# A change to a kernel

A Trainium2 kernel in Tile. Each change is traced through the code before it is run; then its result is given, and at the end why.

## The inputs

From the reference program:

~~~python
kernel_name = 'mk_perceiver_d2_seqx_r4_8e91da'
~~~

The reference program's inputs, by name, type and shape:

~~~text
x: float32 [32, 64, 256]
ctx_1024: float32 [32, 1601, 256]
mask_BxS2_ik0: int32 [32, 1601]
L0_xattn_wq: float32 [256, 256]
L0_xattn_bq: float32 [256]
L0_xattn_wk: float32 [256, 256]
L0_xattn_bk: float32 [256]
L0_xattn_wv: float32 [256, 256]
L0_xattn_bv: float32 [256]
L0_xattn_wo: float32 [256, 256]
L0_xattn_bo: float32 [256]
L0_attn_basis_q: float32 [32, 256]
L0_attn_phase_q: float32 [256, 32]
L0_attn_amp_q: float32 [256, 32]
L0_attn_basis_k: float32 [32, 256]
L0_attn_phase_k: float32 [256, 32]
L0_attn_amp_k: float32 [256, 32]
L0_attn_basis_v: float32 [32, 256]
L0_attn_phase_v: float32 [256, 32]
L0_attn_amp_v: float32 [256, 32]
L0_attn_basis_o: float32 [32, 256]
L0_attn_phase_o: float32 [256, 32]
L0_attn_amp_o: float32 [256, 32]
L0_ffn_Wg: float32 [256, 1]
L0_ffn_Wq: float32 [256, 256]
L0_ffn_Wk: float32 [256, 256]
L0_ffn_Wv: float32 [256, 256]
L0_ffn_Wo: float32 [256, 256]
L1_xattn_q_w: float32 [256, 256]
L1_xattn_q_b: float32 [256]
L1_xattn_k_w: float32 [256, 256]
L1_xattn_k_b: float32 [256]
L1_xattn_v_w: float32 [256, 256]
L1_xattn_v_b: float32 [256]
L1_attn_ln_gamma: float32 [256]
L1_attn_ln_beta: float32 [256]
L1_attn_w_qkv: float32 [256, 3072]
L1_attn_w_out: float32 [1024, 256]
L1_attn_log_temp: float32 [1]
L1_ffn_Wq: float32 [256, 512]
L1_ffn_bq: float32 [512]
L1_ffn_bn_gamma: float32 [64]
L1_ffn_bn_beta: float32 [64]
L1_ffn_sub_key0: float32 [32, 32]
L1_ffn_sub_key1: float32 [32, 32]
L1_ffn_expert_down: float32 [256, 256]
L1_ffn_expert_up: float32 [256, 256]
~~~

## The kernel

This version passes the check below. Parts that the changes do not touch are left out, as marked.

~~~python
import math
from contextlib import ExitStack
import concourse.bass as bass
import concourse.tile as tile
from concourse import bass_isa, mybir
from concourse._compat import with_exitstack
from concourse.masks import make_identity
F32 = mybir.dt.float32
F32R = mybir.dt.float32r
BF16 = mybir.dt.bfloat16
I32 = mybir.dt.int32
AF = mybir.ActivationFunctionType
ALU = mybir.AluOpType
AX = mybir.AxisListType
PSUM = bass.MemoryType.PSUM
DRAM = bass.MemoryType.DRAM
P = 128
NB, NQ, D = 32, 64, 256
NT = NB * NQ // P
NTOK = NB * NQ
NG = NB // 4
NK = 1601
NCH = (NK + P - 1) // P
NKP = NCH * P
NKE = NK + 1
KEYGROUPS = [(0, 3), (3, 3), (6, 3), (9, 2), (11, 2)]
KG = 3 * P
NATGROUPS = [(0, 401), (401, 400), (801, 400), (1201, 400)]
PARTS = (0, 0, 0, 1, 1, 2)
QPARTS = (0, 1, 2, 0, 1, 0)
NH = 32
INNER = 1024
MAGIC = 12582912.0
NEG = -1.0e30
class Kernel:
    def __init__(self, ctx, tc, ins, out):
# ... lines 37 to 39 left out
        self.const = ctx.enter_context(tc.tile_pool(name="const", bufs=1))
        self.X = self.const.tile([P, NT, D], F32, tag="X", name="X")
        self.ident = self.const.tile([P, P], F32, tag="ident", name="ident")
        make_identity(nc, self.ident)
        self.identb = self.const.tile([P, P], BF16, tag="identb", name="identb")
        nc.vector.tensor_copy(self.identb, self.ident)
        self.mhalf = self.const.tile([P, NT], F32, tag="mhalf", name="mhalf")
        nc.gpsimd.memset(self.mhalf, -0.5)
        self.sc = ctx.enter_context(tc.tile_pool(name="sa1_sc", bufs=1))
        keep = ctx.enter_context(tc.tile_pool(name="keep", bufs=1, space=DRAM))
        self.hd = keep.tile([P, NT, D], F32, tag="hd", name="hd")
        self.wid = keep.tile([2, P, 3 * INNER], BF16, tag="wid", name="wid")
        self.wod = keep.tile([P, 8, D], BF16, tag="wod", name="wod")
        self.mh = self.const.tile([P, NT], F32, tag="mh", name="mh")
    def evac(self, dst, src):
        self.flip ^= 1
        if self.flip:
            self.nc.scalar.copy(dst, src)
        else:
            self.nc.vector.tensor_copy(dst, src)
    def load_natural(self, dst, src):
        self.nc.sync.dma_start(dst, src.rearrange("(n p) m -> p n m", p=P))
    def load_cols(self, pool, src, n, name):
        t = pool.tile([P, n], F32, tag=name, name=name)
        with self.nc.allow_non_contiguous_dma(reason="a bias, once"):
            self.nc.sync.dma_start(t, src.rearrange("(n p) -> p n", p=P))
        return t
    def load_row(self, pool, src, n, name):
        t = pool.tile([P, n], F32, tag=name, name=name)
        self.nc.sync.dma_start(t, src.unsqueeze(0).to_broadcast([P, n]))
        return t
    def load_weight(self, pool, name):
        w = pool.tile([P, 2, D], F32, tag=name, name=name)
        self.load_natural(w, self.ins[name])
        return w
    def load_weight_T(self, pool, ps, name):
        raw = pool.tile([P, 2, D], F32, tag="wraw", name=f"raw_{name}", bufs=2)
        self.load_natural(raw, self.ins[name])
        w = pool.tile([P, 2, D], F32, tag=name, name=name)
        for ic in range(2):
            tp = ps.tile([P, 512], F32, tag="mm", name=f"tp_{name}_{ic}")
            for oc in range(2):
                self.nc.tensor.transpose(
                    tp[:, oc * P : (oc + 1) * P], raw[:, oc, ic * P : (ic + 1) * P], self.ident
                )
            self.evac(w[:, ic, :], tp[:, :D])
        return w
    def inv_sqrt(self, pool, var, eps, name):
        nc = self.nc
        shape = list(var.shape)
        v = pool.tile(shape, F32, tag="isq_v", name=f"{name}_v")
        y = pool.tile(shape, F32, tag="isq_y", name=f"{name}_y")
        t = pool.tile(shape, F32, tag="isq_t", name=f"{name}_t")
# ... lines 93 to 100 left out
    def norm_stats(self, pool, src, name):
        nc = self.nc
        st = pool.tile([P, NT, 6], F32, tag="ln_st", name=f"{name}_st")
        mv = pool.tile([P, NT, 2], F32, tag="ln_mv", name=f"{name}_mv")
        for t in range(NT):
            nc.vector.bn_stats(st[:, t, :], src[:, t, :])
            nc.vector.bn_aggr(mv[:, t, :], st[:, t, :])
        return mv, self.inv_sqrt(pool, mv[:, :, 1], 1e-5, name)
    def layernorm_T(self, pool, ps, dst, name):
        nc = self.nc
        mv, rstd = self.norm_stats(pool, self.X, name)
        for g in range(4):
            xn = pool.tile([P, 4, D], F32, tag="ln_xn", name=f"{name}_xn{g}", bufs=2)
# ... lines 114 to 119 left out
            for cc in range(2):
                tp = ps.tile([P, 512], F32, tag="mm", name=f"{name}_tp{g}_{cc}")
# ... lines 122 to 126 left out
    def project(self, ps, w, xT, col, n, name):
        t = ps.tile([P, 512], F32, tag="mm", name=name)
        for cc in range(2):
            self.nc.tensor.matmul(
                t[:, :n], w[:, cc, col : col + P], xT[:, cc, :], start=(cc == 0), stop=(cc == 1)
            )
        return t
    def rsqrt(self, pool, var, eps, name):
        nc = self.nc
        shape = list(var.shape)
        v = pool.tile(shape, F32, tag="rq_v", name=f"{name}_v")
        y = pool.tile(shape, F32, tag="rq_y", name=f"{name}_y")
        t = pool.tile(shape, F32, tag="rq_t", name=f"{name}_t")
# ... lines 140 to 146 left out
    def split_fp32r(self, pool, src, name, tag):
        nc = self.nc
        hi = pool.tile(list(src.shape), F32R, tag=f"{tag}_hi", name=f"{name}_hi")
        lo = pool.tile(list(src.shape), F32R, tag=f"{tag}_lo", name=f"{name}_lo")
        nc.vector.tensor_copy(hi, src)
        nc.vector.tensor_tensor(lo, src, hi.bitcast(F32), ALU.subtract)
        return hi, lo
    def cosine(self, pool, dst, ph, name, tags):
# ... lines 155 to 159 left out
        n = pool.tile(shape, F32, tag=tags[0], name=f"{name}_n")
        r = pool.tile(shape, F32, tag=tags[1], name=f"{name}_r")
# ... lines 162 to 169 left out
    WNAMES = (
# ... lines 171 to 173 left out
    def load_x(self, t, n):
        xin = self.ins["x"].rearrange("b q d -> (b q) d").rearrange("(t p) d -> p t d", p=P)
        self.nc.sync.dma_start(self.X[:, t : t + n, :], xin[:, t : t + n, :])
    def biases(self, wp, n, which):
        b = self.WNAMES[n][3]
        got = []
        for x in which:
            full = self.ins[b % x if n else b + x]
            if x == "v":
                got.append(self.load_row(wp, full, D, f"b{x}{n}"))
            else:
                got.append(self.load_cols(wp, full, 2, f"b{x}{n}"))
        return got
    def stream_setup(self, wp, bg, bank):
# ... lines 188 to 193 left out
        self.wT = wp.tile([P, D], F32, tag="wT", name="wT")
        self.woT = wp.tile([NH, D], F32, tag="woT", name="woT")
        self.basT = wp.tile([P, 2, P], F32, tag="basT", name="basT")
        ph = bg.tile([P, 2, 4 * NH], F32, tag="kz", name="ph")
        am = bg.tile([P, 2, 4 * NH], F32, tag="pT", name="am")
        bas = bg.tile([P, D], F32, tag="kT", name="bas")
# ... lines 200 to 207 left out
        self.own = wp.tile([P, 8], F32, tag="own", name="own")
# ... lines 209 to 211 left out
        self.blk = wp.tile([P, P], F32, tag="blk", name="blk")
# ... lines 213 to 215 left out
        self.blkb = wp.tile([P, P], BF16, tag="blkb", name="blkb")
        nc.vector.tensor_copy(self.blkb, self.blk)
        yield
        self.eye = wp.tile([P, NQ], F32, tag="eye", name="eye")
        nc.vector.tensor_tensor(self.eye, self.ident[:, :64], self.ident[:, 64:], ALU.add)
        tri = bg.tile([P, P], F32, tag="oT", name="tri")
# ... lines 222 to 226 left out
        self.tri = wp.tile([P, NQ], F32, tag="tri", name="tri64")
# ... lines 228 to 230 left out
        self.v2 = wp.tile([P, 4, 8, 32], F32, tag="v2", name="v2")
        nc.gpsimd.memset(self.v2, 0.0)
        nc.gpsimd.memset(self.v2[:, :, :, 16:17], 1.0)
        w = bg.tile([P, 2, 4 * NH], F32, tag="e", name="w_holo")
# ... lines 235 to 239 left out
        for oc in range(2):
# ... lines 241 to 244 left out
        for oc in range(2):
# ... lines 246 to 258 left out
        for c0 in (0, half):
            n = min(half, NK - c0)
            mi = bg.tile([NB, half], I32, tag="kz", name=f"mi{c0}")
# ... lines 262 to 264 left out
            mf = bg.tile([NB, half], BF16, tag="pT", name=f"mf{c0}")
# ... lines 266 to 268 left out
    def temperature(self):
        nc, sc = self.nc, self.sc
        lt = sc.tile([P, 1], F32, tag="lt", name="sa1_lt")
# ... lines 272 to 276 left out
        tr = sc.tile([P, 1], F32, tag="tr", name="sa1_tr")
        tg = sc.tile([P, 1], F32, tag="tg", name="sa1_tg")
# ... lines 279 to 286 left out
    def affine_grids(self, bg):
        nc = self.nc
        self.gb = []
        for i, x in enumerate(("gamma", "beta")):
# ... lines 291 to 296 left out
            m = self.sc.tile([P, 1], F32, tag="gb_m", name=f"sa1_{x}_m")
# ... lines 298 to 300 left out
            t = bg.tile([P, D], F32, tag="sp", name=f"sa1_{x}_t")
# ... lines 302 to 306 left out
    def weight_pieces(self, which):
        if which == "L1_attn_w_qkv":
            return [
                (self.ins[which][i * P : (i + 1) * P, c : c + 256], self.wid[i, :, c : c + 256])
                for i in range(2) for c in range(0, 3 * INNER, 256)
            ]
        return [
            (
                self.ins[which][i * P : (i + 1) * P, :], self.wod[:, i, :]
            )
            for i in range(8)
        ]
    def weight_max(self, bg, which, got):
        nc = self.nc
        for i, (src, _) in enumerate(self.weight_pieces(which)):
            shape = [P] + list(src.shape)[1:]
            w = bg.tile(shape, F32, tag="sp", name=f"{which}_a{i}")
# ... lines 324 to 331 left out
    def weight_grid(self, which, got):
        m = self.all_max(self.sc, got, f"{which}_am")
        yield
        self.wscale[which] = self.grid(self.sc, m, f"{which}_g")
        yield
    def weight_round(self, bg, which):
        nc = self.nc
        for i, (src, dst) in enumerate(self.weight_pieces(which)):
            shape = [P] + list(src.shape)[1:]
            w = bg.tile(shape, F32, tag="sp", name=f"{which}_b{i}")
# ... lines 342 to 344 left out
            r = bg.tile(shape, BF16, tag="spr", name=f"{which}_r{i}")
# ... lines 346 to 350 left out
    def twice_normed(self, small, bg, t):
        nc = self.nc
        h = bg.tile([P, D], F32, tag="sp", name=f"sa1_h{t}")
        for i, src in enumerate((self.X[:, t, :], h)):
            name = f"sa1_n{i}_{t}"
            st = small.tile([P, 2, 6], F32, tag="st", name=f"{name}_st")
            mv = small.tile([P, 2, 2], F32, tag="mv", name=f"{name}_mv")
# ... lines 358 to 371 left out
    def stream(self):
        nc, tc, ins = self.nc, self.tc, self.ins
        with ExitStack() as ctx:
            def pool(tag, bufs=1, **kw):
                return ctx.enter_context(tc.tile_pool(name=f"st_{tag}", bufs=bufs, **kw))
# ... lines 377 to 389 left out
            ps_t = pool("pst", 2, space=PSUM)
            ps_m = pool("psm", 2, space=PSUM)
            ps_a = pool("psa", 1, space=PSUM)
            ctx.enter_context(tc.manual_schedule())
            self.rows = dram.tile([NB, 3, NKP], BF16, tag="rows", name="rows")
            self.wscale = {}
            acc = ps_a.tile([P, 8, NQ], F32, tag="acc", name="acc")
            nc.vector.memset(acc, 0.0)
            def layer(b):
                return b // NB
            def nrows(b):
                return (96, 98) if layer(b) == 0 else (97, 99)
            def bank(name):
                return ps_m.tile([P, 512], F32, tag="mm", name=name)
            def normed(g, name):
                x = self.X[:, 2 * g : 2 * g + 2, :]
                st = small.tile([P, 2, 6], F32, tag="st", name=f"{name}_st{g}")
                mv = small.tile([P, 2, 2], F32, tag="mv", name=f"{name}_mv{g}")
                for t in range(2):
                    nc.vector.bn_stats(st[:, t, :], x[:, t, :])
                    nc.vector.bn_aggr(mv[:, t, :], st[:, t, :])
                rstd = self.rsqrt(small, mv[:, :, 1], 1e-5, f"{name}_rs{g}")
                yield
                xn = bg.tile([P, 2, D], F32, tag="xn", name=f"{name}_xn{g}")
                for t in range(2):
                    nc.vector.tensor_scalar(
                        xn[:, t, :], x[:, t, :], mv[:, t, 0:1], rstd[:, t : t + 1],
                        ALU.subtract, ALU.mult,
                    )
                yield
                tp = bank(f"{name}_xt{g}")
                for cc in range(2):
                    for t in range(2):
                        nc.tensor.transpose(
                            tp[:, (2 * cc + t) * P : (2 * cc + t + 1) * P],
                            xn[:, t, cc * P : (cc + 1) * P], self.ident,
                        )
                xT = bg.tile([P, 2, 2 * P], F32, tag="xT", name=f"{name}_xT{g}")
                nc.scalar.copy(xT, tp.rearrange("p (c n) -> p c n", c=2))
                yield
                return xT
            def project(dst, w, xT, name):
                t = bank(name).rearrange("p (c n) -> p c n", c=2)
                for oc in range(2):
                    for cc in range(2):
                        nc.tensor.matmul(
                            t[:, oc, :], w[:, cc, oc * P : (oc + 1) * P], xT[:, cc, :],
                            start=(cc == 0), stop=(cc == 1),
                        )
                return t
            qsts = {}
            def queries(n, g):
                name = f"xa{n}"
                if g == 0 and n == 1:
                    self.load_natural(self.wq, ins[self.WNAMES[n][0]])
                xT = yield from normed(g, name)
                qp = project(None, self.wq, xT, f"{name}_qp{g}")
                qf = bg.tile([P, 2, 2 * P], F32, tag="qf", name=f"{name}_qf{g}")
                for oc in range(2):
                    nc.vector.tensor_scalar(
                        qf[:, oc, :], qp[:, oc, :], self.bq[n][:, oc : oc + 1],
                        0.25 if n else 1.0, ALU.add, ALU.mult,
                    )
                yield
                qs = bg.tile([P, 3, 2, 2 * P], BF16, tag="e", name=f"{name}_qs{g}")
                nc.vector.tensor_copy(qs[:, 0], qf)
                nc.gpsimd.tensor_tensor(qf, qf, qs[:, 0], ALU.subtract)
                yield
                nc.vector.tensor_copy(qs[:, 1], qf)
                nc.gpsimd.tensor_tensor(qs[:, 2], qf, qs[:, 1], ALU.subtract)
                yield
                qd = dq.tile([3, D, 2 * P], BF16, tag="qd", name=f"{name}_qd{g}")
                nc.sync.dma_start(qd.rearrange("s (c p) n -> p s c n", p=P), qs)
                yield
                yield
                q = kq.tile([P, 16, 2 * P], BF16, tag="qst", name=f"{name}_qst{g}")
                for s, part in enumerate(QPARTS):
                    nc.sync.dma_start(
                        q[16 * s : 16 * s + 16], qd[part].rearrange("(h d) n -> d h n", d=16)
                    )
                if n == 1:
                    nc.gpsimd.memset(q[96:97], 1.0)
                qsts[NG * n + g] = q
                yield
            def heads_out(raw, name, f=""):
# ... lines 475 to 480 left out
                rs = small.tile([P, 16], F32, tag="rs", name=f"{name}_rc")
                nc.vector.reciprocal(rs, tp[:, :, 16])
                o = bg.tile([P, 16, 16], F32, tag=f + "o", name=f"{name}_o")
# ... lines 484 to 488 left out
            def flipped(o, name, f=""):
                tp = bank(f"{name}_oT").rearrange("p (c n) -> p c n", n=P)
                for c in range(2):
                    nc.tensor.transpose(tp[:, c, :], o[:, c * P : (c + 1) * P], self.ident)
                oT = bg.tile([P, 2, P], F32, tag=f + "oT", name=f"{name}_oTs")
                nc.scalar.copy(oT, tp[:, :2, :])
                yield
                return oT
            def finish(n, t):
                name = f"xa{n}_{t}"
                raw = bg.tile([P, 8, NQ], F32, tag="fraw", name=f"{name}_raw")
# ... lines 500 to 518 left out
            def attention(g, name, qT, kT, mask, out):
                def own_keys(t, c):
                    kz = bg.tile([P, 2, 8, NQ], F32, tag="kz", name=f"{name}_kz{g}_{t}_{c}")
                    for b in range(2):
                        nc.gpsimd.tensor_tensor(
                            kz[:, b],
                            kT[:, c, (2 * t + b) * NQ : (2 * t + b + 1) * NQ]
                            .unsqueeze(1).to_broadcast([P, 8, NQ]),
                            self.own.unsqueeze(2).to_broadcast([P, 8, NQ]), ALU.mult,
                        )
                        yield
                    return kz
                for t in range(2):
                    e = bg.tile([P, 2, 8, NQ], F32, tag="e", name=f"{name}_e{g}_{t}")
                    kz = yield from own_keys(t, 0)
                    for c in range(2):
# ... lines 535 to 548 left out
                        mx = small.tile([P, 8], F32, tag="mx8", name=f"{name}_mx{g}_{t}_{c}")
# ... lines 550 to 558 left out
                    pT = bg.tile([P, 8, P], F32, tag="pT", name=f"{name}_pT{g}_{t}")
# ... lines 560 to 580 left out
                    raw = bg.tile([P, 8, NQ], F32, tag="kz", name=f"{name}_raw{g}_{t}")
# ... lines 582 to 601 left out
            def self0(g):
# ... lines 603 to 609 left out
                rT = bg.tile([3 * NH, 2 * P], F32, tag="oT", name=f"sa0_rT{g}")
# ... lines 611 to 618 left out
                qT = bg.tile([P, 2, 2 * P], F32, tag="qf", name=f"sa0_qT{g}")
# ... lines 620 to 627 left out
                kT = bg.tile([P, 2, 2 * P], F32, tag="kT", name=f"sa0_kT{g}")
# ... lines 629 to 632 left out
                def out(t, oT):
# ... lines 634 to 639 left out
                    ro = bg.tile([NH, P], F32, tag="ro", name=f"sa0_rs{g}_{t}")
# ... lines 641 to 648 left out
            def ffn0(g):
# ... lines 650 to 657 left out
                def two(tag):
                    return small.tile([P, 2], F32, tag=f"ff_{tag}", name=f"ff0_{tag}{g}")
                def wide(tag, dt=F32):
                    return bg.tile([P, 2, NQ], dt, tag=f"ff_{tag}", name=f"ff0_{tag}{g}")
# ... lines 662 to 704 left out
                qT = bg.tile([P, 2, 2 * P], F32, tag="qf", name=f"ff0_qT{g}")
# ... lines 706 to 708 left out
                kT = bg.tile([P, 2, 2 * P], F32, tag="kT", name=f"ff0_kT{g}")
# ... lines 710 to 714 left out
                def out(t, oT):
                    ao = bank(f"ff0_ao{g}_{t}")
                    for c in range(2):
                        nc.tensor.matmul(
                            ao[:, :D], oT[:, c, :], self.wff[3][:, c, :],
                            start=(c == 0), stop=(c == 1),
                        )
                    x = self.X[:, 2 * g + t, :]
                    nc.vector.scalar_tensor_tensor(
                        x, ao[:, :D], gsel[:, t : t + 1], x, ALU.mult, ALU.add
                    )
                    yield
                yield from attention(g, "ff0", qT, kT, mask, out)
            def load(b, g):
                c0, n = KEYGROUPS[g]
                raw = inp.tile([P, 2, KG], F32, tag="raw", name=f"raw{b}_{g}")
                nc.sync.dma_start(
                    raw[:, :, : n * P],
                    ins["ctx_1024"][b % NB, :, c0 * P : (c0 + n) * P].rearrange(
                        "(c p) n -> p c n", p=P
                    ),
                )
                return raw
            def split(b, g, raw):
                n = KEYGROUPS[g][1] * P
                hi = inp.tile([P, 2, KG], F32R, tag="chi", name=f"chi{b}_{g}")
                lo = inp.tile([P, 2, KG], F32R, tag="clo", name=f"clo{b}_{g}")
                nc.vector.tensor_copy(hi[:, :, :n], raw[:, :, :n])
                nc.gpsimd.tensor_tensor(
                    lo[:, :, :n], raw[:, :, :n], hi[:, :, :n].bitcast(F32), ALU.subtract
                )
                return hi, lo
            kds, vs, ksts = {}, {}, {}
            seq = [(b, g) for b in range(2 * NB) for g in range(len(KEYGROUPS))]
            def weight(n, x):
                raw = inp.tile([P, 2, D], F32, tag="raw", name=f"wraw{n}_{x}")
                self.load_natural(raw, ins[self.WNAMES[n][x]])
                return raw
            def cut(raw, n, x):
                return self.split_fp32r(wp, raw, f"w{n}_{x}", f"w{x}")
            def projections():
# ... lines 756 to 760 left out
                for i, (b, g) in enumerate(seq):
                    c0, n = KEYGROUPS[g]
                    k0 = c0 * P
                    m = min(n * P, NKE - k0)
                    if b % NB == 0 and g == 0:
                        parts[i + 1] = split(*seq[i + 1], raws.pop(i + 1))
                        if b == 0:
# ... lines 768 to 771 left out
                    if g == 0:
                        kds[b] = dkv.tile([3, D, NKP], BF16, tag="kd", name=f"kd{b}")
                        vs[b] = []
                    v = vp_.tile(
                        [P, n, 16, 17], F32, tag=f"v{g}", name=f"v{b}_{g}", bufs=3 if g < 2 else 2
                    )
                    nc.gpsimd.memset(v[:, :, :, 16:17], 1.0)
                    vs[b] += [v[:, i0] for i0 in range(n)]
                    if i + 2 < len(seq):
                        raws[i + 2] = load(*seq[i + 2])
                    if i + 1 < len(seq) and i + 1 in raws:
                        parts[i + 1] = split(*seq[i + 1], raws.pop(i + 1))
                    hi, lo = parts.pop(i)
                    ks = work.tile([P, 3, 2, KG], BF16, tag="ks", name=f"ks{b}_{g}")
                    r = work.tile([P, 2, KG], F32, tag="kr", name=f"kr{b}_{g}", bufs=1)
                    bias = self.bk[layer(b)]
                    for oc in range(2):
                        kp = ps_m.tile([P, 512], F32, tag="mm", name=f"kp{b}_{g}_{oc}")
                        o = slice(oc * P, (oc + 1) * P)
                        j = 0
                        for cc in range(2):
                            for w, x in ((0, hi), (0, lo), (1, hi)):
                                nc.tensor.matmul(
                                    kp[:, :m], wk[w][:, cc, o], x[:, cc, :m],
                                    start=(j == 0), stop=(j == 5),
                                )
                                j += 1
                        nc.scalar.activation(
                            ks[:, 0, oc, :m], kp[:, :m], AF.Identity, bias=bias[:, oc : oc + 1]
                        )
                        nc.vector.scalar_tensor_tensor(
                            r[:, oc, :m], kp[:, :m], bias[:, oc : oc + 1], ks[:, 0, oc, :m],
                            ALU.add, ALU.subtract,
                        )
# ... lines 806 to 814 left out
                    for i0 in range(0, n, 2):
                        two = min(2, n - i0)
                        vp = ps_m.tile([P, 2, D], F32, tag="mm", name=f"vp{b}_{g}_{i0}")
                        for i1 in range(two):
                            o = slice((i0 + i1) * P, (i0 + i1 + 1) * P)
                            j = 0
                            for cc in range(2):
                                for x, w in ((hi, 0), (hi, 1), (lo, 0)):
                                    nc.tensor.matmul(
                                        vp[:, i1, :], x[:, cc, o], wv[w][:, cc, :],
                                        start=(j == 0), stop=(j == 5),
                                    )
                                    j += 1
                        nc.scalar.copy(
                            v[:, i0 : i0 + two, :, :16],
                            vp[:, :two, :].rearrange("p c (h d) -> p c h d", d=16),
                        )
                        yield 6 * two * D
            PER_BATCH = sum(
                12 * max(min(n * P, NKE - c0 * P), P) + 6 * D * n for c0, n in KEYGROUPS
            )
            def fetch(u):
                b, q4 = divmod(u, 4)
                first, NA = (1, 98) if layer(b) == 0 else (0, 99)
                k = kp_.tile([P, 4, NKE], BF16, tag="kst", name=f"kst{u}")
                for s, part in enumerate(PARTS):
                    nc.sync.dma_start(
                        k[16 * s : 16 * s + 16, :, :NK],
                        kds[b][part, 64 * q4 : 64 * q4 + 64, :NK].rearrange(
                            "(h d) n -> d h n", d=16
                        ),
                    )
                nc.sync.dma_start(
                    k[96:NA, :, :NK],
                    self.rows[b % NB, first:, :NK].unsqueeze(1).to_broadcast([NA - 96, 4, NK]),
                )
                ksts[u] = k
            def tokens(u):
                b, q4 = divmod(u, 4)
                return qsts[b // 4], 4 * q4, slice((b % 4) * NQ, (b % 4 + 1) * NQ)
            def maxima(u):
                q, h0, tok = tokens(u)
                k = ksts[u]
                NR, NA = nrows(u // 4)
                mx = small.tile([P, 2, 4], F32, tag="mx", name=f"mx{u}")
                for p in range(2):
                    for g, (k0, n) in enumerate(NATGROUPS):
                        sp = ps_n.tile([P, 512], F32, tag="sp", name=f"sp{u}_{p}_{g}")
                        for j in range(2):
                            nc.tensor.matmul(
                                sp[64 * j : 64 * j + 64, :n], q[:NR, h0 + 2 * p + j, tok],
                                k[:NR, 2 * p + j, k0 : k0 + n], start=True, stop=True,
                            )
                        nc.vector.tensor_reduce(mx[:, p, g : g + 1], sp[:, :n], AX.X, ALU.max)
                        yield
                neg = small.tile([P, 2], F32, tag="neg", name=f"neg{u}")
                mm = small.tile([P, 2, 3], BF16, tag="mm", name=f"mm{u}")
                nc.gpsimd.memset(mm[:, :, 0:1], 1.0)
                nc.vector.tensor_reduce(neg, mx, AX.X, ALU.max, negate=True)
                nc.vector.tensor_copy(mm[:, :, 1], neg)
                nc.vector.tensor_tensor(mm[:, :, 2], neg, mm[:, :, 1], ALU.subtract)
                yield
                rp = ps_t.tile([P, 512], F32, tag="tp", name=f"rp{u}")
                for p in range(2):
                    nc.tensor.matmul(
                        rp[96:NA, p * P : (p + 1) * P], mm[:, p, 99 - NA :], self.identb,
                        start=True, stop=True,
                    )
                nc.scalar.copy(
                    q[96:NA, h0 : h0 + 4, tok],
                    rp[96:NA, : 2 * P].rearrange("p (h n) -> p h n", n=NQ),
                )
                yield
            def probabilities(u, i):
                q, h0, tok = tokens(u)
                k = ksts[u]
                NA = nrows(u // 4)[1]
                two = min(2, NCH - 2 * i)
                m = min(P, NK - 2 * i * P)
                sp = ps_t.tile([P, 2, 4, NQ], F32, tag="tp", name=f"tp{u}_{i}")
# ... lines 895 to 901 left out
                e = pt.tile([P, 2, 4, NQ], F32, tag="e", name=f"e{u}_{i}")
                nc.scalar.activation(e[:m, :two], sp[:m, :two], AF.Exp)
                return e
            def weighted(u, i, e):
                b, q4 = divmod(u, 4)
                slot = 2 * q4 + b % 2
                v = vs[b]
                for c in range(2 * i, min(2 * i + 2, NCH)):
                    m = min(P, NK - c * P)
                    for h in range(4):
                        nc.tensor.matmul(
                            acc[32 * h : 32 * h + 17, slot, :], v[c][:m, 4 * q4 + h, :],
                            e[:m, c - 2 * i, h, :], start=(c == 0), stop=(c == NCH - 1),
                        )
            NU = 2 * NB * 4
            proj = projections()
            made = [0]
            def keys_values(target):
                while made[0] < target * PER_BATCH:
                    got = next(proj, None)
                    if got is None:
                        return
                    made[0] += got
            ends, spare, groups, current = [], [], [], []
            def prepare():
                yield from self.affine_grids(bg)
                for which, n in (("L1_attn_w_qkv", 24), ("L1_attn_w_out", 8)):
                    got = self.sc.tile([P, n], F32, tag=f"wm{n}", name=f"{which}_m")
                    yield from self.weight_max(bg, which, got)
                    yield from self.weight_grid(which, got)
                    yield from self.weight_round(bg, which)
                yield from self.temperature()
            def end_step():
                for queue in (ends, spare):
                    while queue:
                        n, t, steps = queue[0]
                        if next(steps, True) is None:
                            return
                        queue.pop(0)
                        if n == 1:
                            spare.append((2, t, self.twice_normed(small, bg, t)))
                        elif n == 0 and t % 2 == 1:
                            g = t // 2
                            groups.append((128 + 16 * g - 2, self0(g)))
                            groups.append((128 + 16 * g - 1, ffn0(g)))
            def group_step():
                while current or groups:
                    if not current:
                        groups.sort(key=lambda x: x[0])
                        current.append(groups.pop(0)[1])
                    if next(current[0], True) is None:
                        return
                    current.pop()
# ... lines 955 to 957 left out
            self.wq = wp.tile([P, 2, D], F32, tag="wq", name="wq")
            self.load_natural(self.wq, ins[self.WNAMES[0][0]])
            self.bq, self.bk, self.bv = self.biases(wp, 0, "q"), self.biases(wp, 0, "k"), []
            ones = bg.tile([NB, NKP], BF16, tag="e", name="ones")
# ... lines 962 to 966 left out
            steps = queries(0, 0)
            while made[0] < PER_BATCH:
                next(steps, None)
                made[0] += next(proj)
            for _ in steps:
                pass
            fetch(0)
            fetch(1)
            LEAD = 1.5
            keys_values(1.3)
            for _ in maxima(0):
                pass
            keys_values(LEAD)
            groups.append((15, self.stream_setup(wp, bg, bank)))
            late = []
            for u in range(NU):
                b, q4 = divmod(u, 4)
                if u == 132:
                    spare.append((2, 0, prepare()))
                if u % 16 == 1 and u + 15 < NU:
                    groups.append((u + 15, queries(*divmod((u + 15) // 16, NG))))
                if 2 <= u + 2 < NU and u + 2 not in ksts:
                    fetch(u + 2)
                nat = maxima(u + 1) if u + 1 < NU else iter(())
                for i in range(4):
                    now = []
# ... lines 993 to 996 left out
                    for done in late:
                        weighted(*done)
                        if done[1] == 6 and done[0] % 8 == 7:
                            n, t = divmod(done[0] // 8, NT)
                            ends.append((n, t, finish(n, t)))
# ... lines 1002 to 1004 left out
                    group_step()
                    keys_values(LEAD + (4 * u + i + 1) / 16.0)
# ... lines 1007 to 1011 left out
            ends.append((1, NT - 1, finish(1, NT - 1)))
            while ends or spare:
                end_step()
            assert not groups and not current
    def all_max(self, pool, cols, name):
        nc = self.nc
        part = pool.tile([P, 1], F32, tag="am_part", name=f"{name}_part")
        got = pool.tile([P, 1], F32, tag=name, name=name)
        nc.vector.tensor_reduce(part, cols, AX.X, ALU.max)
        nc.gpsimd.partition_all_reduce(got, part, P, bass_isa.ReduceOp.max)
        return got
    def grid(self, pool, m, name):
        nc = self.nc
        m2 = pool.tile([P, 1], F32, tag="gr_m", name=f"{name}_m")
        f = pool.tile([P, 1], F32, tag="gr_f", name=f"{name}_f")
        c = pool.tile([P, 1], F32, tag="gr_c", name=f"{name}_c")
        s = pool.tile([P, 1], F32, tag=f"{name}_s", name=f"{name}_s")
        inv = pool.tile([P, 1], F32, tag=f"{name}_i", name=f"{name}_i")
# ... lines 1030 to 1033 left out
        for _ in range(3):
# ... lines 1035 to 1038 left out
    def times(self, pool, a, b, name):
        t = pool.tile([P, 1], F32, tag=name, name=name)
        self.nc.vector.tensor_tensor(t, a, b, ALU.mult)
        return t
    def below(self, pool, k, name):
        c = pool.tile([P, 1], F32, tag=name, name=name)
        self.nc.vector.tensor_scalar(c, k, 1.0, 0.5, ALU.min, ALU.mult)
        self.nc.vector.tensor_scalar(c, c, -0.5, None, ALU.add)
        return c
    def floor_ints(self, pool, dst, x, k, c, name):
        nc = self.nc
        t = pool.tile(list(x.shape), F32, tag="fi_t", name=f"{name}_t")
        nc.scalar.activation(t, x, AF.Identity, bias=c, scale=k)
        nc.vector.tensor_scalar(dst, t, MAGIC, MAGIC, ALU.add, ALU.subtract)
    def floor_to(self, pool, dst, x, factor, name):
        nc = self.nc
        shape = list(x.shape)
        t = pool.tile(shape, F32, tag="fl_t", name=f"{name}_t")
        r = pool.tile(shape, BF16, tag="fl_r", name=f"{name}_r")
        g = pool.tile(shape, BF16, tag="fl_g", name=f"{name}_g")
        nc.vector.tensor_scalar(t, x, factor, MAGIC, ALU.mult, ALU.add)
        nc.vector.tensor_scalar(r, t, MAGIC, 127.0, ALU.subtract, ALU.min)
        nc.vector.scalar_tensor_tensor(g, x, factor, r, ALU.mult, ALU.is_lt)
        nc.gpsimd.tensor_tensor(dst, r, g, ALU.subtract)
    def round_to(self, pool, dst, x, factor, name):
        nc = self.nc
        t = pool.tile(list(x.shape), F32, tag="rd_t", name=f"{name}_t", bufs=2)
        nc.vector.tensor_scalar(t, x, factor, MAGIC, ALU.mult, ALU.add)
        nc.vector.tensor_scalar(dst, t, MAGIC, 127.0, ALU.subtract, ALU.min)
    def exact_exp(self, pool, x, name):
        nc = self.nc
        n = pool.tile([P, 1], F32, tag="ex_n", name=f"{name}_n")
        r = pool.tile([P, 1], F32, tag="ex_r", name=f"{name}_r")
        p = pool.tile([P, 1], F32, tag="ex_p", name=f"{name}_p")
        e = pool.tile([P, 1], I32, tag="ex_e", name=f"{name}_e")
# ... lines 1074 to 1084 left out
    def l1_self(self):
        nc, tc, ins = self.nc, self.tc, self.ins
        INNER = 1024
        with ExitStack() as ctx:
            sc = self.sc
            temp = self.temp
            keep = ctx.enter_context(tc.tile_pool(name="sa1_keep", bufs=1))
            wout = keep.tile([P, 8, D], BF16, tag="wout", name="sa1_wout")
            v2 = keep.tile([P, NB, 512], BF16, tag="v2", name="sa1_v2")
            rz = keep.tile([P, NT, 2, 8], F32, tag="rz", name="sa1_rz")
            negb = keep.tile([P, P], BF16, tag="negb", name="sa1_negb")
            nc.vector.tensor_scalar(negb, self.ident, -1.0, None, ALU.mult)
            late = ctx.enter_context(ExitStack())
            with ExitStack() as qk:
                with ExitStack() as hw:
                    hwp = hw.enter_context(tc.tile_pool(name="sa1_hw", bufs=1, side="right"))
                    hT = hwp.tile([P, 2, NTOK], BF16, tag="hT", name="sa1_hT")
                    wi = hwp.tile([P, 2, 3 * INNER], BF16, tag="wi", name="sa1_wi")
                    s_h, s_w, s_o = self.l1_grids(sc, hT, wi, wout)
                    qkp = qk.enter_context(tc.tile_pool(name="sa1_qk", bufs=1))
                    qT = qkp.tile([P, 8, NTOK], BF16, tag="qT", name="sa1_qT")
                    kT = qkp.tile([P, 8, NTOK], BF16, tag="kT", name="sa1_kT")
                    fl = hw.enter_context(tc.tile_pool(name="sa1_fl", bufs=3, side="right"))
                    ps = hw.enter_context(tc.tile_pool(name="sa1_ps", bufs=4, space=PSUM))
                    def qkv_T(oc, g, name):
                        t = ps.tile([P, 2, 512], F32, tag="mm", name=name)
                        for cc in range(2):
                            for i in range(2):
                                n = (2 * g + i) * 512
                                nc.tensor.matmul(
                                    t[:, i, :], wi[:, cc, oc * P : (oc + 1) * P],
                                    hT[:, cc, n : n + 512], start=(cc == 0), stop=(cc == 1),
                                )
                        return t
                    mx = sc.tile([P, 48], F32, tag="mxq", name="sa1_mxq")
# ... lines 1120 to 1139 left out
                    for b2 in range(NB // 2):
                        t = ps.tile([P, 2, 512], F32, tag="mm", name=f"sa1_v{b2}")
# ... lines 1142 to 1155 left out
                ep = late.enter_context(tc.tile_pool(name="sa1_e", bufs=1, side="right"))
                e = ep.tile([P, NT, 2, 8, NQ], F32, tag="e", name="sa1_e")
                fl = qk.enter_context(tc.tile_pool(name="sa1_fl2", bufs=2))
                ps = qk.enter_context(tc.tile_pool(name="sa1_ps2", bufs=4, space=PSUM))
                def dots(t, name):
                    d = ps.tile([P, 2, 8, NQ], F32, tag="mm", name=name)
                    for j in range(2):
                        r = slice(64 * j, 64 * j + 64)
                        for p in range(8):
                            for b2 in range(2):
                                n = (2 * t + b2) * NQ
                                nc.tensor.matmul(
                                    d[64 * b2 : 64 * b2 + 64, j, p, :], qT[r, p, n : n + NQ],
                                    kT[r, p, n : n + NQ], start=True, stop=True,
                                )
                    return d
                mx = sc.tile([P, NT], F32, tag="mxd", name="sa1_mxd")
# ... lines 1173 to 1183 left out
                for t in range(NT):
                    d = dots(t, f"sa1_dq{t}").rearrange("p j a k -> p (j a) k")
                    y = fl.tile([P, 16, NQ], F32, tag="y", name=f"sa1_y{t}")
                    r = fl.tile([P, 16, NQ], BF16, tag="r", name=f"sa1_r{t}")
                    g = fl.tile([P, 16, NQ], BF16, tag="g", name=f"sa1_g{t}")
                    f = fl.tile([P, 16, NQ], BF16, tag="f", name=f"sa1_f{t}")
                    top = fl.tile([P, 16], F32, tag="top", name=f"sa1_top{t}")
# ... lines 1191 to 1207 left out
            fl = ctx.enter_context(tc.tile_pool(name="sa1_fl3", bufs=2))
            mx = sc.tile([P, NT], F32, tag="mxo", name="sa1_mxo")
            with tc.tile_pool(name="sa1_pst", bufs=2, space=PSUM) as ps_t, tc.tile_pool(
                name="sa1_pso", bufs=2, space=PSUM
            ) as ps_o:
                for t in range(NT):
                    et = e[:, t].rearrange("p j a k -> p (j a) k")
                    x_ = fl.tile([P, 16, NQ], F32, tag="x", name=f"sa1_x{t}")
# ... lines 1216 to 1221 left out
                    r = fl.tile([P, 2, 4, P], BF16, tag="r", name=f"sa1_ra{t}")
                    g = fl.tile([P, 2, 4, P], BF16, tag="g", name=f"sa1_ga{t}")
# ... lines 1224 to 1228 left out
                    tp = ps_t.tile([P, 2, 4, P], F32, tag="tp", name=f"sa1_tp{t}")
# ... lines 1230 to 1238 left out
                    aT = fl.tile([P, 2, 4, P], BF16, tag="aT", name=f"sa1_aT{t}")
                    nc.scalar.copy(aT, tp)
                    ox = ps_o.tile([P, 2, 4, P], F32, tag="ox", name=f"sa1_ox{t}")
# ... lines 1242 to 1265 left out
            fop = ctx.enter_context(tc.tile_pool(name="sa1_fo", bufs=1))
            fo = fop.tile([P, NT, D], F32, tag="fo", name="sa1_fo")
            mf = sc.tile([P, NT // 2], F32, tag="mxf", name="sa1_mxf")
            with tc.tile_pool(name="sa1_psf", bufs=4, space=PSUM) as ps:
                for t2 in range(NT // 2):
                    fp = ps.tile([P, 2, D], F32, tag="mm", name=f"sa1_fp{t2}")
                    for i in range(2):
                        t = 2 * t2 + i
                        oi = fl.tile([P, 8, P], BF16, tag="oi", name=f"sa1_oi{t}")
# ... lines 1275 to 1293 left out
            for g in range(4):
                f = fl.tile([P, 4, D], BF16, tag="ff", name=f"sa1_ff{g}")
# ... lines 1296 to 1298 left out
    def l1_grids(self, sc, hT, wi, wout):
        nc, tc = self.nc, self.tc
        with ExitStack() as ctx:
            pool = ctx.enter_context(tc.tile_pool(name="sa1_g", bufs=1))
            fl = ctx.enter_context(tc.tile_pool(name="sa1_gf", bufs=2))
            ps = ctx.enter_context(tc.tile_pool(name="sa1_gps", bufs=4, space=PSUM))
            h = pool.tile([P, NT, D], F32, tag="h", name="sa1_h")
# ... lines 1306 to 1311 left out
            for g in range(8):
                hi = fl.tile([P, 2, D], BF16, tag="hi", name=f"sa1_hi{g}")
                self.floor_to(fl, hi, h[:, 2 * g : 2 * g + 2, :], i_h, f"sa1_fh{g}")
                for cc in range(2):
                    tp = ps.tile([P, 2, P], BF16, tag="tpb", name=f"sa1_ht{g}_{cc}")
# ... lines 1317 to 1325 left out
    def l1_ffn(self):
        nc, tc, ins = self.nc, self.tc, self.ins
        NE, NKEY, PAD = 256, 32, 36
        SENT, HIT = -1.0e30, 1.0e30
        with ExitStack() as ctx:
            one = ctx.enter_context(tc.tile_pool(name="pk_one", bufs=1))
            hT = one.tile([P, 2, NTOK], F32, tag="hT", name="pk_hT")
            qT = one.tile([P, 4, NTOK], F32, tag="qT", name="pk_qT")
            G = one.tile([P, NT, NE], F32, tag="G", name="pk_G")
            kbd = one.tile([P, P], F32, tag="kbd", name="pk_kbd")
            grp = one.tile([P, 4], F32, tag="grp", name="pk_grp")
            up = one.tile([P, 2, D], F32, tag="up", name="pk_up")
            self.load_natural(up, ins["L1_ffn_expert_up"])
            n2 = one.tile([P, NT, 16], F32, tag="n2", name="pk_n2")
# ... lines 1340 to 1342 left out
            with tc.tile_pool(name="pk_p", bufs=1) as pool, tc.tile_pool(
                name="pk_ps", bufs=4, space=PSUM
            ) as ps:
                wq = pool.tile([P, 2, 512], F32, tag="wq", name="pk_wq")
                self.load_natural(wq, ins["L1_ffn_Wq"])
                bq = self.load_cols(pool, ins["L1_ffn_bq"], 4, "pk_bq")
                gam = pool.tile([P, 1], F32, tag="gam", name="pk_gam")
                bet = pool.tile([P, 1], F32, tag="bet", name="pk_bet")
# ... lines 1351 to 1354 left out
                sk = pool.tile([P, NKEY], F32, tag="sk", name="pk_sk")
                for i in range(4):
                    nc.sync.dma_start(sk[32 * i : 32 * i + 32], ins[f"L1_ffn_sub_key{i % 2}"])
                sq = pool.tile([P, NKEY], F32, tag="sq", name="pk_sq")
                kn = pool.tile([P, 1], F32, tag="kn", name="pk_kn")
# ... lines 1360 to 1365 left out
                ks = pool.tile([P, 4, NKEY], F32, tag="ks", name="pk_ks")
                for i in range(4):
                    nc.vector.tensor_scalar(ks[:, i, :], sk, grp[:, i : i + 1], None, ALU.mult)
                tp = ps.tile([P, 512], F32, tag="mm", name="pk_kt")
# ... lines 1370 to 1372 left out
                st = pool.tile([P, 4, 4, 6], F32, tag="st", name="pk_st")
# ... lines 1374 to 1381 left out
                mv = pool.tile([P, 4, 2], F32, tag="mv", name="pk_mv")
                for c in range(4):
                    nc.vector.bn_aggr(mv[:, c, :], st[:, c].rearrange("p a b -> p (a b)"))
                av = pool.tile([P, 2, 64], F32, tag="av", name="pk_av")
# ... lines 1386 to 1391 left out
                t1 = pool.tile([P, 1], F32, tag="t1", name="pk_t1")
                mean = pool.tile([P, 1], F32, tag="mean", name="pk_mean")
                nc.vector.tensor_reduce(t1, mv[:, :, 0], AX.X, ALU.add)
                mp = ps.tile([P, 512], F32, tag="mm", name="pk_mp")
                nc.tensor.matmul(mp[:, :1], avf, t1, start=True, stop=True)
                nc.vector.tensor_copy(mean, mp[:, :1])
                dm = pool.tile([P, 4], F32, tag="dm", name="pk_dm")
# ... lines 1399 to 1402 left out
                vp = ps.tile([P, 512], F32, tag="mm", name="pk_vp")
                nc.tensor.matmul(vp[:, :1], avf, t1, start=True, stop=True)
                var = pool.tile([P, 1], F32, tag="var", name="pk_var")
# ... lines 1406 to 1408 left out
                for tg in range(4):
                    sl = slice(tg * 512, (tg + 1) * 512)
                    np_ = ps.tile([P, 4, 4, 4], F32, tag="mm", name=f"pk_np{tg}")
                    for c in range(4):
# ... lines 1413 to 1415 left out
                        q2 = pool.tile([P, 512], F32, tag="q2", name=f"pk_q2{tg}_{c}", bufs=2)
# ... lines 1417 to 1429 left out
                for t in range(NT):
                    gp = ps.tile([P, 512], F32, tag="mm", name=f"pk_gp{t}")
# ... lines 1432 to 1437 left out
            work = ctx.enter_context(tc.tile_pool(name="pk_w", bufs=2))
            ps_s = ctx.enter_context(tc.tile_pool(name="pk_pss", bufs=2, space=PSUM))
            ps_t = ctx.enter_context(tc.tile_pool(name="pk_pst", bufs=2, space=PSUM))
            ps_o = ctx.enter_context(tc.tile_pool(name="pk_pso", bufs=2, space=PSUM))
            outv = self.out.rearrange("b q d -> (b q) d").rearrange("(t p) d -> t p d", p=P)
            for t in range(NT):
                sp = ps_s.tile([P, 16, NKEY], F32, tag="sp", name=f"pk_sp{t}")
# ... lines 1445 to 1449 left out
                s = work.tile([P, 16, PAD], F32, tag="s", name=f"pk_s{t}")
# ... lines 1451 to 1455 left out
                m8 = work.tile([P, 16, 8], F32, tag="m8", name=f"pk_m8{t}")
# ... lines 1457 to 1459 left out
                hit = work.tile([P, 16, PAD], F32, tag="hit", name=f"pk_hit{t}")
                for g in range(16):
                    nc.vector.match_replace(hit[:, g, :], m8[:, g, :], s[:, g, :], HIT)
                w = work.tile([P, 16, NKEY], F32, tag="w", name=f"pk_wt{t}")
# ... lines 1464 to 1467 left out
                z = work.tile([P, 16], F32, tag="z", name=f"pk_z{t}")
# ... lines 1469 to 1473 left out
                pr = work.tile([P, 8, 8, NKEY], F32, tag="pr", name=f"pk_pr{t}")
# ... lines 1475 to 1479 left out
                we = work.tile([P, NE], F32, tag="we", name=f"pk_we{t}")
# ... lines 1481 to 1483 left out
                rest = work.tile([P, 1], F32, tag="rest", name=f"pk_rest{t}")
# ... lines 1485 to 1489 left out
                tp = ps_t.tile([P, 2, P], F32, tag="tp", name=f"pk_tp{t}")
                for ec in range(2):
                    nc.tensor.transpose(tp[:, ec, :], we[:, ec * P : (ec + 1) * P], self.ident)
                aT = work.tile([P, 2, P], F32, tag="aT", name=f"pk_aT{t}")
                nc.scalar.copy(aT, tp)
                op = ps_o.tile([P, 512], F32, tag="op", name=f"pk_op{t}")
# ... lines 1496 to 1499 left out
                y = work.tile([P, D], F32, tag="y", name=f"pk_y{t}")
                nc.vector.tensor_tensor(y, op[:, :D], self.X[:, t, :], ALU.add)
                nc.sync.dma_start(outv[t], y)
    def run(self):
        self.stream()
        self.l1_self()
        self.l1_ffn()
@with_exitstack
def kernel_body(ctx: ExitStack, tc: tile.TileContext, ins: dict, out: bass.AP):
    Kernel(ctx, tc, ins, out).run()
def kernel(**inputs):
# ... lines 1511 to 1515 left out
    for name, value in inputs.items():
# ... lines 1517 to 1523 left out
        ins[name] = nc.dram_tensor(
            f"in_{name}_dram", a.shape, mybir.dt.from_np(a.dtype), kind="ExternalInput"
        ).ap()
    out = nc.dram_tensor("out_0_dram", (NB, NQ, D), F32, kind="ExternalOutput").ap()
# ... lines 1528 to 1532 left out
~~~

## The check

Each version is built for the chip and then run in the instruction-level simulator with its race detector on. The run must end, and the outputs must be finite and agree with the reference within bounds. A version can fail by a data race, a semaphore race, a deadlock, NaN or inf, wrong values, a read of memory that it has not written, or a refusal by the build. The simulator fills memory that was never written with NaN and refuses most reads of bytes that still belong to an earlier tile. Tile gives a tile its slot at its first write; tiles of one tag take their slots in the order in which the code first writes them, while other ready work may be reordered; a deadlock over slots is found when the kernel is built.

## Change 1, to the kernel above

~~~diff
--- before.py
+++ after.py
@@ -399,7 +399,9 @@
                 return b // NB
             def nrows(b):
                 return (96, 98) if layer(b) == 0 else (97, 99)
+            banks = [0]
             def bank(name):
+                banks[0] += 1
                 return ps_m.tile([P, 512], F32, tag="mm", name=name)
             def normed(g, name):
                 x = self.X[:, 2 * g : 2 * g + 2, :]
@@ -786,7 +788,7 @@
                     r = work.tile([P, 2, KG], F32, tag="kr", name=f"kr{b}_{g}", bufs=1)
                     bias = self.bk[layer(b)]
                     for oc in range(2):
-                        kp = ps_m.tile([P, 512], F32, tag="mm", name=f"kp{b}_{g}_{oc}")
+                        kp = bank(f"kp{b}_{g}_{oc}")
                         o = slice(oc * P, (oc + 1) * P)
                         j = 0
                         for cc in range(2):
@@ -814,7 +816,7 @@
                     )
                     for i0 in range(0, n, 2):
                         two = min(2, n - i0)
-                        vp = ps_m.tile([P, 2, D], F32, tag="mm", name=f"vp{b}_{g}_{i0}")
+                        vp = bank(f"vp{b}_{g}_{i0}").rearrange("p (i d) -> p i d", i=2)
                         for i1 in range(two):
                             o = slice((i0 + i1) * P, (i0 + i1 + 1) * P)
                             j = 0
@@ -916,8 +918,10 @@
             NU = 2 * NB * 4
             proj = projections()
             made = [0]
-            def keys_values(target):
-                while made[0] < target * PER_BATCH:
+            def keys_values(target, slack=0.0):
+                while made[0] < target * PER_BATCH and (
+                    banks[0] < 2 or made[0] < (target - slack) * PER_BATCH
+                ):
                     got = next(proj, None)
                     if got is None:
                         return
@@ -985,7 +989,8 @@
                     spare.append((2, 0, prepare()))
                 if u % 16 == 1 and u + 15 < NU:
                     groups.append((u + 15, queries(*divmod((u + 15) // 16, NG))))
-                if 2 <= u + 2 < NU and u + 2 not in ksts:
+                if u + 2 < NU and u + 2 not in ksts:
+                    keys_values((u + 2) // 4 + 1)
                     fetch(u + 2)
                 nat = maxima(u + 1) if u + 1 < NU else iter(())
                 for i in range(4):
@@ -1002,8 +1007,9 @@
                             next(ends[-1][2])
                     late = now
                     next(nat, None)
+                    banks[0] = 0
                     group_step()
-                    keys_values(LEAD + (4 * u + i + 1) / 16.0)
+                    keys_values(LEAD + (4 * u + i + 1) / 16.0, 0.15)
                     end_step()
                 for _ in nat:
                     pass
~~~

### Trace

1. Hunks in order.
 - Hunk 1: a list `banks = [0]`, and `bank()` adds 1 to it per call. It still returns `ps_m.tile([P, 512], F32, tag="mm")`.
 - Hunk 2: `kp` comes from `bank(...)`. Pool `ps_m`, tag `mm`.
 - Hunk 3: `vp` comes from `bank(...)` rearranged to `[P, 2, 256]`. Same pool and tag.
 - Hunk 4: `keys_values(target, slack=0.0)` may stop early, once two banks have been taken and `made` is within `slack` of the target.
 - Hunk 5: `2 <= u + 2` is dropped, and `keys_values((u + 2) // 4 + 1)` runs before `fetch(u + 2)`. Touches the DRAM `kd`, the `v` tiles and `kst`.
 - Hunk 6: `banks[0] = 0` before `group_step()`, and slack 0.15 in the inner loop.

2. Names and shapes. `banks` and `bank` are defined in `stream` before `projections` and `keys_values`, and each is a closure of the same function. The list is mutated, never rebound, so no nonlocal problem arises. `kp` keeps 512 fp32, one 2 KiB bank. For `vp`, 512 = 2 × 256 matches `"p (i d) -> p i d"` with i=2. A rearranged view is then sliced `vp[:, i1, :]` as a matmul output, and `vp[:, :two, :].rearrange("p c (h d) -> p c h d", d=16)` splits 256 into 16 × 16. The printed `project` already slices `bank(name).rearrange(...)` for matmul outputs. In the last trip of a 3-chunk group, `two` is 1; only `vp[:, 0, :]` is written and only `:1` is read, so no unwritten PSUM is read.

3. Accumulation in one bank. Two groups, i1=0 and i1=1, run one after the other into the same bank: six matmuls with start at j==0 and stop at j==5. The Trainium skill's PSUM page says a second `first_mm` clears written bits over the whole bank but not data. The i1=0 group is finished before i1=1 starts, so its sum stays. This order is untouched by the diff.

4. Does the early stop leave a key batch unfinished when `fetch` reads it? PER_BATCH: the key widths are 384, 384, 384, 256, 194, summing to 1602, so 12 × 1602 = 19224; the values give 6 × 256 × 13 = 19968; the total is 39192. The key yield is in lines 806 to 814, left out. Before the change, `made` at the start of unit u was at least (1.5 + u/4) batches. At u=2 that is 2.0, and `fetch(4)` needs batches 0 and 1, exactly 2. So the old margin was zero at every u%4==2, and the accounting must already mark whole batches. With slack, u=2 may start at 1.85; then `keys_values((2 + 2) // 4 + 1)` has target 2 and slack 0, and the loop runs to 2.0. At u=130 the call has target 132 // 4 + 1 = 34, and batch 33 is the one fetched. At u=250 the target is 64, all batches; the last fetch, at u=253, has 255 // 4 + 1 = 64. `kds[b]` therefore exists and its writes have been emitted before every fetch. Closed by the added call.

5. Does `keys_values` with slack 0 behave as before? The condition becomes `made < target and (banks < 2 or made < target)`, which reduces to the old one. `keys_values(1.3)` and `keys_values(LEAD)` are unchanged. Every trip either raises `made` or returns on None, so the Python loop ends. With slack, two banks taken end it only when `made >= (target - 0.15) * PER_BATCH`, about 5879 units behind.

6. u=0 and u=1 under the altered condition. `u + 2` is at least 2 always, so the dropped test was always true. At u=0, target 1, already met; `fetch(2)` runs as before. At u=254, `u + 2 < 256` is false, so no fetch.

7. Can production now run further ahead and exhaust `v` slots (3 for g<2, else 2)? The forced target (u+2)//4 + 1 is at most u/4 + 1.5, the figure the old code had already reached there. The inner target is the same number, less a possible slack. So at each program point no more projection work has been emitted than before. A third-generation `v` tile is first written no earlier relative to `weighted` of older batches, and its release waits on accessors emitted no later relative to it. Lag reduces pressure.

8. Does lag starve a reader of `v`? `weighted(u, ...)` reads `vs[b]` with b = u // 4, and `fetch(u)` at u−2 forced batches through b complete, values included, because the batch sum counts the value yields. At u=4 batch 1 was forced at u=2. Closed.

9. Is a bank held across a yield when the catch-up burst takes several banks? With two slots in tag `mm`, a generator holding one bank with a later read leaves one slot, and a bank taken while both slots are held by banks with a later read could deadlock. The old code ran projection steps right after each `group_step()`, at 39192/16 ≈ 2450 units per trip, against about 3072 for one two-chunk value step. The new burst at u%4==2 can be up to about 5879 units, a few steps. The printed users, `normed`, `queries` and `flipped`, each evacuate before `yield`: `nc.scalar.copy(xT, ...)`, the `qf` pair, `nc.scalar.copy(oT, tp[:, :2, :])`. `ffn0`'s `out` consumes `ao` before its yield. The printed lines of `heads_out` read `tp` in `reciprocal`, with parts left out; `attention`'s score lines are left out too. On the projection side `kp` is read by the activation and by `scalar_tensor_tensor`, and `vp` by `scalar.copy` before its yield. No printed line holds a bank across a yield.

10. Queue order and the burst. `fetch` and `load` both go out on sync. The burst is emitted before `fetch(u + 2)`, so its `kd` writes precede the reads in program order, and Tile adds the DRAM waits. The Trainium skill's DMA page says the same queue does not order two DMAs, so it is that semaphore wait on completion that counts; the tracked `kd` tile supplies it. The loads come two groups ahead inside `projections`, unchanged. The `kst` buffer count is left out; the fetches stay at the same place in the unit order.

11. Layer switch, b=32, g=0: `self.bk[layer(b)]` and the new weights are read no earlier than before. The lines that make them are left out, but being later cannot move a read ahead of its writer. Numerics are untouched: same matmuls, same operands, same sums.

12. Weighing. The riskiest access is `fetch(u + 2)` reading `kds[b]` after a slackened schedule; `keys_values((u + 2) // 4 + 1)` with slack zero closes it. The remaining doubt is a slot cycle over `mm` in lines left out. The forecast is a pass.

Verdict before the run: it passes the check (chance of passing: 86 in 100).

### Result

The version passed the check.

## Why change 1 passed

A near version produced NaN or inf:

~~~text
NonfiniteError: kd28_28827 has 12352 nan elements, 12.054965646470956%
~~~

From that version to this one:

~~~diff
--- before.py
+++ after.py
@@ -990,5 +990,6 @@
                 if u % 16 == 1 and u + 15 < NU:
                     groups.append((u + 15, queries(*divmod((u + 15) // 16, NG))))
-                if 2 <= u + 2 < NU and u + 2 not in ksts:
+                if u + 2 < NU and u + 2 not in ksts:
+                    keys_values((u + 2) // 4 + 1)
                     fetch(u + 2)
                 nat = maxima(u + 1) if u + 1 < NU else iter(())
~~~

The easiest break was `fetch(u + 2)` reading `kds[b]` before the projections of that batch had been emitted. The slack of 0.15 lets the inner loop stop early: at the start of u=110 only 1.5 + 27.5 − 0.15 = 28.85 batches are assured, while `fetch(112)` needs all 29 through batch 28. The shortfall may reach 0.15 × 39192, about 5879 units, and the last key group costs 12 × 194 + 6 × 2 × 256 = 5400, so all of it can be missing.

The near version's message fits. One read `kds[b][part, 64 * q4 : 64 * q4 + 64, :NK]` covers 64 × 1601 = 102464 elements; 12352 is 12.05497% of that and equals 64 × 193, where 193 = 1601 − 1408 is the last group's share. The unit is likely 112; the message names only `kd28`.

The added `keys_values((u + 2) // 4 + 1)`, with slack 0, brings `made` to 29 batches before the fetch. The rule, from the code and the message: a DRAM read issued ahead of its write in program order finds unwritten bytes, and a tracked dependency cannot make it wait for a later write. The dropped `2 <= u + 2` was always true.

On a chip. No chip run of this version is shown, and a pass in the simulator leaves that open.

The trace in hindsight. The forecast was right. Step 4 decided it: the margin at every u%4==2 had been zero, the slack takes it below zero, and the slack-free call restores it. Its sums recount: 19224 + 19968 = 39192, and targets 2, 34 and 64 at u=2, 130 and 250. Step 7's bound also holds, since (u + 2) // 4 + 1 never exceeds u/4 + 1.5. Step 4 leaned on the left-out key yield, and step 9 on left-out parts of `attention` and `heads_out`; the pass settles step 9's doubt about a slot cycle on tag `mm`, as far as the build goes.

To carry over. When a producer run from a work budget is allowed to lag, compute its smallest progress at each read of its output, and check that a slack-free catch-up is issued before that read.
